# Graph-attention layer with layer norm in raw Bass: scratch output of the variance pass and PSUM bank numbers of the node-update epilogue

A Trainium2 kernel in raw Bass, reviewed for correctness before it was run.

## The reference

~~~python
import numpy as np
import jax
import jax.numpy as jnp
def _softmax(x, axis=-1):
    return jax.nn.softmax(x, axis=axis)
def _gelu(x):
    return jax.nn.gelu(x, approximate=True)
def _silu(x):
    return jax.nn.silu(x)
def _sigmoid(x):
    return jax.nn.sigmoid(x)
def _layernorm(x, axis=-1, eps=1e-05):
    m = jnp.mean(x, axis=axis, keepdims=True)
    v = jnp.var(x, axis=axis, keepdims=True)
    return (x - m) / jnp.sqrt(v + eps)
def _scatter_add(tgt, idx, src, axis=0):
    return tgt.at[idx].add(src)
def _segment_sum(src, seg, n):
    return jax.ops.segment_sum(src, seg, n)
kernel_name = 'mk_gnn_preln_d1_gnn_r64_c17fb7'
def setup_inputs(seed: int=0):
    np.random.seed(seed)
    _w = jnp.asarray
    def _rec_inputs():
        import jax
        import jax.numpy as jnp
        _gk = jax.random.key(seed)
        x = -0.0003929 + 0.9999 * jax.random.normal(jax.random.fold_in(_gk, 1), (256, 1024), jnp.float32)
        _s = jax.random.randint(jax.random.fold_in(_gk, 2), (4096,), 0, 256, jnp.int32)
        _d = jax.random.randint(jax.random.fold_in(_gk, 3), (4096,), 0, 256, jnp.int32)
        _loop = jnp.arange(256, dtype=jnp.int32)
        src = jnp.concatenate([_s, _d, _loop])
        dst = jnp.concatenate([_d, _s, _loop])
        _o = jnp.argsort(dst, stable=True)
        src = src[_o]
        dst = dst[_o]
        return (x, src, dst)
    x, src, dst = _rec_inputs()
    def _L0_gnn_setup():
        import jax, jax.numpy as jnp
        import numpy as np
        NH, NO = (64, 192)
        N = NH + NO
        E_HH, E_OO, E_HO = (128, 640, 256)
        E = E_HH + E_OO + E_HO
        D = 1024
        key = jax.random.key(seed)
        ks = jax.random.split(key, 12)
        w = lambda k, s: jax.random.normal(k, s, jnp.float32) * 0.02
        return {'n_f': jax.random.normal(ks[0], (N, D), jnp.float32), 'W_hh': w(ks[1], (2 * D, D)), 'b_hh': jnp.zeros((D,), jnp.float32), 'W_oo': w(ks[2], (2 * D, D)), 'b_oo': jnp.zeros((D,), jnp.float32), 'W_ho': w(ks[3], (2 * D, D)), 'b_ho': jnp.zeros((D,), jnp.float32), 'W_a': w(ks[4], (D, 1)), 'b_a': jnp.zeros((1,), jnp.float32), 'W_hn': w(ks[5], (2 * D, D)), 'b_hn': jnp.zeros((D,), jnp.float32), 'W_on': w(ks[6], (2 * D, D)), 'b_on': jnp.zeros((D,), jnp.float32), 'edge_src': jax.random.randint(ks[7], (E,), 0, N, jnp.int32), 'edge_dst': jax.random.randint(ks[8], (E,), 0, N, jnp.int32)}
    _L0_gnn_all = _L0_gnn_setup()
    _L0_gnn_in = {k: v for k, v in _L0_gnn_all.items() if k in ('W_hh', 'b_hh', 'W_oo', 'b_oo', 'W_ho', 'b_ho', 'W_a', 'b_a', 'W_hn', 'b_hn', 'W_on', 'b_on')}
    del _L0_gnn_all
    return {'x': x, 'src': src, 'dst': dst, 'L0_gnn_W_hh': _L0_gnn_in['W_hh'], 'L0_gnn_b_hh': _L0_gnn_in['b_hh'], 'L0_gnn_W_oo': _L0_gnn_in['W_oo'], 'L0_gnn_b_oo': _L0_gnn_in['b_oo'], 'L0_gnn_W_ho': _L0_gnn_in['W_ho'], 'L0_gnn_b_ho': _L0_gnn_in['b_ho'], 'L0_gnn_W_a': _L0_gnn_in['W_a'], 'L0_gnn_b_a': _L0_gnn_in['b_a'], 'L0_gnn_W_hn': _L0_gnn_in['W_hn'], 'L0_gnn_b_hn': _L0_gnn_in['b_hn'], 'L0_gnn_W_on': _L0_gnn_in['W_on'], 'L0_gnn_b_on': _L0_gnn_in['b_on']}
def reference(x, src, dst, L0_gnn_W_hh, L0_gnn_b_hh, L0_gnn_W_oo, L0_gnn_b_oo, L0_gnn_W_ho, L0_gnn_b_ho, L0_gnn_W_a, L0_gnn_b_a, L0_gnn_W_hn, L0_gnn_b_hn, L0_gnn_W_on, L0_gnn_b_on):
    import jax
    import jax.numpy as jnp
    def _L0_gnn_ref(n_f, W_hh, b_hh, W_oo, b_oo, W_ho, b_ho, W_a, b_a, W_hn, b_hn, W_on, b_on, edge_src, edge_dst):
        import jax, jax.numpy as jnp
        import numpy as np
        NH, NO = (64, 192)
        N = NH + NO
        E_HH, E_OO, E_HO = (128, 640, 256)
        E = E_HH + E_OO + E_HO
        D = 1024
        feat = jnp.concatenate([n_f[edge_src], n_f[edge_dst]], axis=1)
        e_hh = jax.nn.relu(feat[:E_HH] @ W_hh + b_hh)
        e_oo = jax.nn.relu(feat[E_HH:E_HH + E_OO] @ W_oo + b_oo)
        e_ho = jax.nn.relu(feat[E_HH + E_OO:] @ W_ho + b_ho)
        e_f = jnp.concatenate([e_hh, e_oo, e_ho], axis=0)
        logit = (e_f @ W_a + b_a)[:, 0]
        m = jax.lax.stop_gradient(jax.ops.segment_max(logit, edge_dst, num_segments=N))
        ex = jnp.exp(logit - m[edge_dst])
        den = jax.ops.segment_sum(ex, edge_dst, num_segments=N)
        alpha = ex / den[edge_dst]
        z_f = jax.ops.segment_sum(alpha[:, None] * n_f[edge_src], edge_dst, num_segments=N)
        nf2 = jnp.concatenate([n_f, z_f], axis=1)
        h_new = jax.nn.relu(nf2[:NH] @ W_hn + b_hn)
        o_new = jax.nn.relu(nf2[NH:] @ W_on + b_on)
        return jnp.concatenate([h_new, o_new], axis=0)
    h = jnp.maximum(_layernorm(x, axis=-1), 0.0)
    x = x + _L0_gnn_ref(h, L0_gnn_W_hh, L0_gnn_b_hh, L0_gnn_W_oo, L0_gnn_b_oo, L0_gnn_W_ho, L0_gnn_b_ho, L0_gnn_W_a, L0_gnn_b_a, L0_gnn_W_hn, L0_gnn_b_hn, L0_gnn_W_on, L0_gnn_b_on, src, dst)
    return x
_drawn_inputs = setup_inputs
def setup_inputs(seed=0):
    import zlib
    import numpy as np
    out = dict(_drawn_inputs(seed))
    spreads = {'L0_gnn_b_hh': (0.0, 2.0),
     'L0_gnn_b_oo': (0.0, 2.0),
     'L0_gnn_b_ho': (0.0, 0.8),
     'L0_gnn_b_hn': (0.0, 0.1),
     'L0_gnn_b_on': (0.0, 0.1)}
    factors = {'L0_gnn_W_hh': 21.779, 'L0_gnn_W_oo': 8.0, 'L0_gnn_W_ho': 8.0, 'L0_gnn_W_a': 8.0}
    for name, (base, spread) in spreads.items():
        noise = np.random.default_rng([zlib.crc32(name.encode()), seed]).standard_normal(out[name].shape)
        drawn = base * np.exp(spread * noise) if base else spread * noise
        out[name] = jnp.asarray(drawn.astype(out[name].dtype))
    for name, factor in factors.items():
        out[name] = (out[name] * factor).astype(out[name].dtype)
    return out
~~~

## The kernel before

This version failed with a data race:

~~~text
RaceCondition: Single-core race (core 0)
WRITE(biased) without proper synchronization with prior op WRITE(biased) which is Activation instruction #1, but this WRITE is only synchronized with Activation instructions through #0.
Prior Instruction I-466 : ACT Activation wait:S[sum_ready]>=1 out=[dt.float32@biased_set:[[2048, 128], [1, 1024]], dt.float32@stats_set+4:[[20, 128], [1, 1]]] in=[dt.float32@x_sb_set:[[2048, 128], [1, 1024]], dt.float32@stats_set+2:[[20, 128], [1, 1]], 1, 0] func=ActivationFunctionType.Square  update:S[sq_ready]++1
Current Instruction I-468 : ACT Activation wait:S[sum_ready]>=1 out=[dt.float32@biased_set:[[2048, 128], [1, 1024]], dt.float32@stats_set+5:[[20, 128], [1, 1]]] in=[dt.float32@x_sb_set+1024:[[2048, 128], [1, 1024]], dt.float32@stats_set+3:[[20, 128], [1, 1]], 1, 0] func=ActivationFunctionType.Square  update:S[sq_ready]++1
~~~

~~~python
from contextlib import ExitStack
import concourse.bass as bass
from concourse import mybir
ALU = mybir.AluOpType
ACT = mybir.ActivationFunctionType
AX = mybir.AxisListType
F32 = mybir.dt.float32
F32R = mybir.dt.float32r
I32 = mybir.dt.int32
P = 128
BANK = 512
EPS = 1e-5
ABSENT = -3.0e38
UNROLL = 4
RAW = 8
SPLIT = 2
def gnn_kernel(nc, x, src, dst, w_edge, b_edge, w_a, b_a, w_node, b_node, out, e_types, n_first):
    N, D = x.shape
    E = src.shape[0]
    NT = N // P
    KC = D // P
    ET = E // P
    HALVES = D // BANK
    first_tile = [sum(e_types[:i]) // P for i in range(len(e_types))]
    tiles_of = [e // P for e in e_types]
    NTYPE = len(e_types)
    assert N == 2 * P and D == 2 * BANK and all(e % P == 0 for e in e_types)
    ctx = ExitStack()
    with ctx:
        def sb(name, shape, dt=F32):
            return ctx.enter_context(nc.sbuf_tensor(name, shape, dt))
        def sem(name):
            return ctx.enter_context(nc.semaphore(name))
        x_sb = sb("x_sb", [P, NT, D])
        h_sb = sb("h_sb", [P, NT, D])
        nfT_hi = sb("nfT_hi", [P, 2 * KC, N], F32R)
        nfT_lo = sb("nfT_lo", [P, 2 * KC, N], F32R)
        w_raw = sb("w_raw", [P, RAW, D])
        w_hi = sb("w_hi", [P, SPLIT, D], F32R)
        w_lo = sb("w_lo", [P, SPLIT, D], F32R)
        table = sb("table", [P, 2, NT, 2, D], F32R)
        biased = sb("biased", [P, NT, D])
        bias = sb("bias", [P, 2, D])
        wa_row = sb("wa_row", [P, D])
        ba_col = sb("ba_col", [P, 1])
        junk = biased[:, 0, :]
        ids_rows_i = sb("ids_rows_i", [ET, 2, P], I32)
        ids_rows = sb("ids_rows", [ET, 2, P])
        ids = sb("ids", [P, 2, ET])
        iota_i = sb("iota_i", [P, N], I32)
        iota_row = sb("iota_row", [P, N])
        ident = sb("ident", [P, P])
        ident_r = sb("ident_r", [P, P], F32R)
        zeros_r = sb("zeros_r", [P, N], F32R)
        hot = sb("hot", [P, UNROLL, 4, N], F32R)
        hotT = sb("hotT", [P, 2, 4, P], F32R)
        logit = sb("logit", [P, UNROLL])
        stats = sb("stats", [P, 10, NT])
        pairs = sb("pairs", [P, NT, NTYPE, 2, N])
        shifted = sb("shifted", [P, NT, NTYPE * N])
        soft = sb("soft", [P, 3, NTYPE * N])
        small = sb("small", [P, 8, NT])
        alpha = sb("alpha", [P, NT, N])
        alphaT = sb("alphaT", [P, NT, N])
        out_sb = h_sb
        psum = ctx.enter_context(nc.psum_tensor("psum", [P, 8, BANK], F32))
        pz = [psum[:, 2 * b:2 * b + 2, :].rearrange("p a n -> p (a n)") for b in range(2)]
        p_pair = [psum[:, 4 + c, :] for c in range(NT)]
        p_tr = [psum[:, 6 + b, :] for b in range(2)]
        x_in = sem("x_in")
        ids_in = sem("ids_in")
        small_in = sem("small_in")
        bias_in = sem("bias_in")
        w_in = [sem(f"w_in{i}") for i in range(RAW)]
        consts = sem("consts")
        dve_step = sem("dve_step")
        act_step = sem("act_step")
        pool_step = sem("pool_step")
        ids_f = sem("ids_f")
        ids_T = sem("ids_T")
        ids_ready = sem("ids_ready")
        sum_ready = sem("sum_ready")
        sq_ready = sem("sq_ready")
        var_ready = sem("var_ready")
        std_ready = sem("std_ready")
        norm_ready = sem("norm_ready")
        h_ready = sem("h_ready")
        hT_done = sem("hT_done")
        hT_hi = sem("hT_hi")
        hT_lo = sem("hT_lo")
        hi_ready = sem("hi_ready")
        lo_ready = sem("lo_ready")
        chunk_used = sem("chunk_used")
        prod_done = sem("prod_done")
        tb_biased = sem("tb_biased")
        tb_hi = sem("tb_hi")
        tb_lo = sem("tb_lo")
        hot_ready = sem("hot_ready")
        tr_done = sem("tr_done")
        hotT_ready = sem("hotT_ready")
        gather_done = sem("gather_done")
        logit_ready = sem("logit_ready")
        shi_ready = sem("shi_ready")
        scaled_ready = sem("scaled_ready")
        scatter_done = sem("scatter_done")
        pairs_open = sem("pairs_open")
        pairs_ready = sem("pairs_ready")
        exp_bias = sem("exp_bias")
        exp_done = sem("exp_done")
        alpha_ready = sem("alpha_ready")
        alphaT_done = sem("alphaT_done")
        alphaT_ready = sem("alphaT_ready")
        z_done = sem("z_done")
        z_hi = sem("z_hi")
        z_lo = sem("z_lo")
        y_done = sem("y_done")
        y_biased = sem("y_biased")
        out_ready = sem("out_ready")
        out_saved = sem("out_saved")
        weights = list(w_edge) + list(w_node)
        CH = 2 * KC
        def row(v):
            return v.rearrange("(a d) -> a d", a=1).broadcast_to([P, v.shape[0]])
        def tiles(eng, first, count, step):
            rounds = count // UNROLL
            if rounds >= 2:
                with eng.Fori(0, rounds) as r:
                    for j in range(UNROLL):
                        step(r * UNROLL + (first + j), (first + j) % UNROLL)
            else:
                rounds = 0
            for t in range(first + rounds * UNROLL, first + count):
                step(t, t % UNROLL)
        block = ctx.enter_context(nc.Block())
        @block.sync
        def _(sp):
            sp.dma_start(x_sb[:, :, :], x.rearrange("(t p) d -> p t d", p=P)).then_inc(x_in, 16)
            def load(m, half, c, g):
                rows = weights[m][bass.ds(half * D + c * P, P), :]
                sp.dma_start(w_raw[:, c % RAW, :], rows).then_inc(w_in[c % RAW], 16)
            for m in range(len(weights)):
                def half_matrix(half, base):
                    for c in range(KC):
                        if not (isinstance(base, int) and base + c < RAW):
                            sp.wait_ge(lo_ready, base + (c + 1 - RAW))
                        load(m, half, c, None)
                if m == 0:
                    for half in range(2):
                        half_matrix(half, half * KC)
                else:
                    with sp.Fori(0, 2) as half:
                        half_matrix(half, half * KC + m * CH)
            sp.wait_ge(out_ready, 1)
            sp.dma_start(out[0:n_first, :], out_sb[0:n_first, 0, :]).then_inc(out_saved, 16)
            sp.wait_ge(out_ready, 3)
            sp.dma_start(out[n_first:P, :], out_sb[n_first:P, 0, :]).then_inc(out_saved, 16)
            sp.dma_start(out[P:N, :], out_sb[:, 1, :]).then_inc(out_saved, 16)
            sp.wait_ge(out_saved, 48)
        @block.gpsimd
        def _(pool):
            nc.gpsimd.dma_start(ids_rows_i[:, 0, :], src.rearrange("(t e) -> t e", e=P)).then_inc(ids_in, 16)
            nc.gpsimd.dma_start(ids_rows_i[:, 1, :], dst.rearrange("(t e) -> t e", e=P)).then_inc(ids_in, 16)
            nc.gpsimd.iota(iota_i[:, :], pattern=[[1, N]], base=0, channel_multiplier=0).then_inc(pool_step, 1)
            nc.gpsimd.memset(ident[:, :], 0.0).then_inc(pool_step, 1)
            nc.gpsimd.memset(zeros_r[:, :].bitcast(F32), 0.0).then_inc(consts, 1)
            pool.wait_ge(pool_step, 2)
            nc.gpsimd.affine_select(out=ident[:, :], in_=ident[:, :], compare_op=ALU.not_equal, fill=1.0, base=0,
                                    pattern=[[-1, P]], channel_multiplier=1).then_inc(consts, 1)
            nc.gpsimd.tensor_copy(iota_row[:, :], iota_i[:, :]).then_inc(consts, 1)
            pool.wait_ge(consts, 3)
            nc.gpsimd.tensor_copy(ident_r[:, :], ident[:, :]).then_inc(consts, 1)
            nc.gpsimd.dma_start(wa_row[:, :], row(w_a.rearrange("d a -> (d a)"))).then_inc(small_in, 16)
            nc.gpsimd.dma_start(ba_col[:, :], row(b_a)).then_inc(small_in, 16)
            nc.gpsimd.dma_start(bias[:, 1, :], row(b_node[0])).then_inc(small_in, 16)
            for m, b in enumerate(list(b_edge) + [b_node[1]]):
                if m:
                    pool.wait_ge(tb_biased, 2 * m)
                nc.gpsimd.dma_start(bias[:, 0, :], row(b)).then_inc(bias_in, 16)
        @block.scalar
        def _(act):
            for t in range(NT):
                act.wait_ge(sum_ready, 1)
                nc.scalar.activation(junk[:, :], x_sb[:, t, :], ACT.Square, bias=stats[:, 1, t:t + 1],
                                     accum_out=stats[:, 2, t:t + 1]).then_inc(sq_ready, 1)
            act.wait_ge(var_ready, 1)
            nc.scalar.activation(stats[:, 4, :], stats[:, 3, :], ACT.Sqrt).then_inc(std_ready, 1)
            act.wait_ge(norm_ready, 1)
            for t in range(NT):
                nc.scalar.activation(h_sb[:, t, :], x_sb[:, t, :], ACT.Relu, bias=stats[:, 9, t:t + 1],
                                     scale=stats[:, 8, t:t + 1]).then_inc(h_ready, 1)
            for k in range(0, KC, 2):
                act.wait_ge(hT_done, k // 2 + 1)
                nc.scalar.copy(nfT_hi[:, k:k + 2, :].rearrange("p k n -> p (k n)"),
                               psum[:, 4 + k // 2, :]).then_inc(hT_hi, 1)
            def high_parts(half_index, first):
                for c in range(KC):
                    act.wait_ge(w_in[c % RAW], half_index * 16 + 16)
                    if not (first and c < SPLIT):
                        act.wait_ge(chunk_used, half_index * KC + (c + 1 - SPLIT))
                    nc.scalar.copy(w_hi[:, c % SPLIT, :], w_raw[:, c % RAW, :]).then_inc(hi_ready, 1)
            def transposed(t, q):
                b = q % 2
                act.wait_ge(tr_done, t + 1)
                if not (isinstance(t, int) and t < 2):
                    act.wait_ge(gather_done, t - 1)
                nc.scalar.copy(hotT[:, b, :, :].rearrange("p c e -> p (c e)"), p_tr[b]).then_inc(hotT_ready, 1)
            for m in range(NTYPE):
                for end in range(2):
                    s = 2 * m + end
                    high_parts(s, s == 0)
                    act.wait_ge(tb_biased, s + 1)
                    for t in range(NT):
                        if s >= 2 and s % 2 == 0 and t == 0:
                            act.wait_ge(gather_done, first_tile[m])
                        nc.scalar.copy(table[:, end, t, 0, :], biased[:, t, :]).then_inc(tb_hi, 1)
                tiles(act, first_tile[m], tiles_of[m], transposed)
                act.wait_ge(scatter_done, first_tile[m] + tiles_of[m])
                for c in range(NT):
                    nc.scalar.copy(pairs[:, c, m, :, :].rearrange("p a n -> p (a n)"), p_pair[c]).then_inc(pairs_ready, 1)
            high_parts(2 * NTYPE, False)
            for c in range(NT):
                act.wait_ge(exp_bias, 1)
                nc.scalar.activation(shifted[:, c, :], shifted[:, c, :], ACT.Exp,
                                     bias=small[:, 1, c:c + 1]).then_inc(exp_done, 1)
            act.wait_ge(alphaT_done, 1)
            nc.scalar.copy(alphaT[:, :, :].rearrange("p c n -> p (c n)"), psum[:, 0, :]).then_inc(alphaT_ready, 1)
            for k in range(0, KC, 2):
                act.wait_ge(z_done, k // 2 + 1)
                nc.scalar.copy(nfT_hi[:, KC + k:KC + k + 2, :].rearrange("p k n -> p (k n)"),
                               psum[:, 4 + k // 2, :]).then_inc(z_hi, 1)
            for i in range(1, 4):
                high_parts(2 * NTYPE + i, False)
        @block.vector
        def _(dve):
            step = [0]
            def own(ins):
                step[0] += 1
                ins.then_inc(dve_step, 1)
                dve.wait_ge(dve_step, step[0])
            dve.wait_ge(ids_in, 32)
            nc.vector.tensor_copy(ids_rows[:, :, :], ids_rows_i[:, :, :]).then_inc(ids_f, 1)
            dve.wait_ge(x_in, 16)
            own(nc.vector.tensor_reduce(stats[:, 0, :], x_sb[:, :, :], AX.X, ALU.add))
            nc.vector.tensor_scalar(stats[:, 1, :], stats[:, 0, :], -1.0 / D, None, ALU.mult).then_inc(sum_ready, 1)
            dve.wait_ge(ids_T, 1)
            nc.vector.tensor_copy(ids[:, :, :], p_tr[0][:, 0:2 * ET].rearrange("p (a t) -> p a t", a=2)).then_inc(ids_ready, 1)
            dve.wait_ge(sq_ready, NT)
            nc.vector.tensor_scalar(stats[:, 3, :], stats[:, 2, :], 1.0 / D, EPS, ALU.mult, ALU.add).then_inc(var_ready, 1)
            dve.wait_ge(std_ready, 1)
            own(nc.vector.reciprocal(stats[:, 5, :], stats[:, 4, :]))
            own(nc.vector.tensor_tensor(stats[:, 6, :], stats[:, 5, :], stats[:, 5, :], ALU.mult))
            own(nc.vector.tensor_tensor(stats[:, 7, :], stats[:, 6, :], stats[:, 3, :], ALU.mult))
            own(nc.vector.tensor_scalar(stats[:, 6, :], stats[:, 7, :], -0.5, 1.5, ALU.mult, ALU.add))
            own(nc.vector.tensor_tensor(stats[:, 8, :], stats[:, 5, :], stats[:, 6, :], ALU.mult))
            nc.vector.tensor_tensor(stats[:, 9, :], stats[:, 8, :], stats[:, 1, :], ALU.mult).then_inc(norm_ready, 1)
            for k in range(0, KC, 2):
                dve.wait_ge(hT_hi, k // 2 + 1)
                nc.vector.tensor_tensor(nfT_lo[:, k:k + 2, :].rearrange("p k n -> p (k n)"), psum[:, 4 + k // 2, :],
                                        nfT_hi[:, k:k + 2, :].rearrange("p k n -> p (k n)").bitcast(F32),
                                        ALU.subtract).then_inc(hT_lo, 1)
            def low_parts(half_index, first):
                for c in range(KC):
                    dve.wait_ge(hi_ready, half_index * KC + (c + 1))
                    nc.vector.tensor_tensor(w_lo[:, c % SPLIT, :], w_raw[:, c % RAW, :],
                                            w_hi[:, c % SPLIT, :].bitcast(F32), ALU.subtract).then_inc(lo_ready, 1)
            def one_hots(t, q):
                if not (isinstance(t, int) and t < UNROLL):
                    dve.wait_ge(scatter_done, t + (1 - UNROLL))
                for end in range(2):
                    ins = nc.vector.tensor_scalar(hot[:, q, 2 + end, :], iota_row[:, :],
                                                  ids[:, end, bass.ds(t, 1)], None, ALU.is_equal)
                ins.then_inc(hot_ready, 1)
            def logits(t, q):
                b = q % 2
                dve.wait_ge(gather_done, t + 1)
                nc.vector.scalar_tensor_tensor(out=junk[:, :], in0=pz[b], scalar=0.0, in1=wa_row[:, :], op0=ALU.max,
                                               op1=ALU.mult, accum_out=logit[:, q:q + 1]).then_inc(logit_ready, 1)
                dve.wait_ge(logit_ready, t + 1)
                nc.vector.tensor_scalar(hot[:, q, 1, :], hot[:, q, 2, :].bitcast(F32), logit[:, q:q + 1], None,
                                        ALU.mult).then_inc(shi_ready, 1)
                dve.wait_ge(shi_ready, t + 1)
                nc.vector.scalar_tensor_tensor(out=hot[:, q, 0, :], in0=hot[:, q, 2, :].bitcast(F32),
                                               scalar=logit[:, q:q + 1], in1=hot[:, q, 1, :].bitcast(F32),
                                               op0=ALU.mult, op1=ALU.subtract).then_inc(scaled_ready, 1)
            for m in range(NTYPE):
                first, count = first_tile[m], tiles_of[m]
                for end in range(2):
                    s = 2 * m + end
                    low_parts(s, s == 0)
                    dve.wait_ge(bias_in, 16 * (m + 1))
                    dve.wait_ge(prod_done, s + 1)
                    if s:
                        dve.wait_ge(tb_hi, NT * s)
                    for t in range(NT):
                        made = psum[:, 4 * end + 2 * t:4 * end + 2 * t + 2, :].rearrange("p a n -> p (a n)")
                        if end:
                            ins = nc.vector.tensor_tensor(biased[:, t, :], made, bias[:, 0, :], ALU.add)
                        else:
                            ins = nc.vector.tensor_copy(biased[:, t, :], made)
                    ins.then_inc(tb_biased, 1)
                    dve.wait_ge(tb_biased, s + 1)
                    for t in range(NT):
                        dve.wait_ge(tb_hi, NT * s + t + 1)
                        nc.vector.tensor_tensor(table[:, end, t, 1, :], biased[:, t, :],
                                                table[:, end, t, 0, :].bitcast(F32), ALU.subtract).then_inc(tb_lo, 1)
                if m == 0:
                    dve.wait_ge(ids_ready, 1)
                    dve.wait_ge(small_in, 48)
                one_hots(first, first % UNROLL)
                def step_tile(t, q):
                    one_hots(t + 1, (q + 1) % UNROLL)
                    logits(t, q)
                if count > 1:
                    tiles(dve, first, count - 1, step_tile)
                logits(first + count - 1, (first + count - 1) % UNROLL)
            low_parts(2 * NTYPE, False)
            dve.wait_ge(pairs_ready, NT * NTYPE)
            total = [pairs[:, c, :, 0, :] for c in range(NT)]
            count_ = [pairs[:, c, :, 1, :] for c in range(NT)]
            def by_type(a):
                return a.rearrange("p (m n) -> p m n", m=NTYPE)
            work = [by_type(soft[:, i, :]) for i in range(3)]
            for c in range(NT):
                own(nc.vector.tensor_scalar(work[0], count_[c], 1.0, None, ALU.max))
                own(nc.vector.reciprocal(work[1], work[0]))
                own(nc.vector.tensor_tensor(work[2], total[c], work[1], ALU.mult))
                own(nc.vector.tensor_scalar(work[0], count_[c], 0.0, ABSENT, ALU.is_equal, ALU.mult))
                own(nc.vector.scalar_tensor_tensor(out=by_type(shifted[:, c, :]), in0=work[2], scalar=ba_col[:, 0:1],
                                                   in1=work[0], op0=ALU.add, op1=ALU.add))
                own(nc.vector.tensor_reduce(small[:, 0, c:c + 1], shifted[:, c, :], AX.X, ALU.max))
            nc.vector.tensor_scalar(small[:, 1, :], small[:, 0, :], -1.0, None, ALU.mult).then_inc(exp_bias, 1)
            for c in range(NT):
                dve.wait_ge(exp_done, c + 1)
                own(nc.vector.scalar_tensor_tensor(out=work[0], in0=by_type(shifted[:, c, :]), scalar=1.0,
                                                   in1=count_[c], op0=ALU.mult, op1=ALU.mult,
                                                   accum_out=small[:, 2, c:c + 1]))
                own(nc.vector.tensor_scalar(small[:, 3, c:c + 1], small[:, 2, c:c + 1], 0.5, None, ALU.max))
                own(nc.vector.reciprocal(small[:, 4, c:c + 1], small[:, 3, c:c + 1]))
                own(nc.vector.tensor_tensor(soft[:, 1, 0:N], soft[:, 0, 0:N], soft[:, 0, N:2 * N], ALU.add))
                own(nc.vector.tensor_tensor(soft[:, 2, 0:N], soft[:, 1, 0:N], soft[:, 0, 2 * N:3 * N], ALU.add))
                nc.vector.tensor_scalar(alpha[:, c, :], soft[:, 2, 0:N], small[:, 4, c:c + 1], None,
                                        ALU.mult).then_inc(alpha_ready, 1)
            for k in range(0, KC, 2):
                dve.wait_ge(z_hi, k // 2 + 1)
                nc.vector.tensor_tensor(nfT_lo[:, KC + k:KC + k + 2, :].rearrange("p k n -> p (k n)"),
                                        psum[:, 4 + k // 2, :],
                                        nfT_hi[:, KC + k:KC + k + 2, :].rearrange("p k n -> p (k n)").bitcast(F32),
                                        ALU.subtract).then_inc(z_lo, 1)
            def finish(i, rows, t, banks, n):
                if i:
                    dve.wait_ge(bias_in, 16 * (NTYPE + 1))
                dve.wait_ge(y_done, i + 1)
                own(nc.vector.tensor_tensor(junk[rows, :], psum[rows, banks:banks + 2, :].rearrange("p a n -> p (a n)"),
                                            bias[rows, 1 - i, :], ALU.add))
                nc.vector.scalar_tensor_tensor(out=out_sb[rows, t, :], in0=junk[rows, :], scalar=0.0,
                                               in1=x_sb[rows, t, :], op0=ALU.max, op1=ALU.add).then_inc(out_ready, 1)
                dve.wait_ge(out_ready, n + 1)
            low_parts(2 * NTYPE + 1, False)
            low_parts(2 * NTYPE + 2, False)
            finish(0, slice(0, n_first), 0, 0, 0)
            low_parts(2 * NTYPE + 3, False)
            finish(1, slice(n_first, P), 0, 2, 1)
            finish(1, slice(0, P), 1, 4, 2)
        @block.tensor
        def _(pe):
            pe.wait_ge(ids_f, 1)
            pe.wait_ge(consts, 4)
            for end in range(2):
                ins = nc.tensor.transpose(p_tr[0][:, end * ET:(end + 1) * ET], ids_rows[:, end, :], ident[0:ET, 0:ET])
            ins.then_inc(ids_T, 1)
            pe.wait_ge(h_ready, NT)
            for k in range(0, KC, 2):
                if k == 4:
                    pe.wait_ge(ids_ready, 1)
                for j in range(2):
                    for t in range(NT):
                        ins = nc.tensor.transpose(psum[:, 4 + k // 2, j * N + t * P:j * N + (t + 1) * P],
                                                  h_sb[:, t, (k + j) * P:(k + j + 1) * P], ident[:, :])
                ins.then_inc(hT_done, 1)
            pe.wait_ge(hT_lo, KC // 2)
            def chunk(s, c, outs, k):
                pe.wait_ge(lo_ready, s * KC + c + 1)
                for first_bank, nodes, m_rows in outs:
                    for part, w in ((nfT_hi, w_hi), (nfT_hi, w_lo), (nfT_lo, w_hi)):
                        for h in range(HALVES):
                            ins = nc.tensor.matmul(psum[0:m_rows, first_bank + h, :], part[:, k, nodes],
                                                   w[:, c % SPLIT, h * BANK:(h + 1) * BANK],
                                                   start=(outs_open[0] and part is nfT_hi and w is w_hi),
                                                   stop=(outs_close[0] and part is nfT_lo))
                ins.then_inc(chunk_used, 1)
                return ins
            outs_open, outs_close = [False], [False]
            def product(s, outs, ks):
                for c in range(KC):
                    outs_open[0] = ks[c] == 0
                    outs_close[0] = ks[c] == last_k[0]
                    chunk(s, c, outs, ks[c])
            last_k = [KC - 1]
            def transposes(t, q):
                b = q % 2
                pe.wait_ge(hot_ready, t + 1)
                if not (isinstance(t, int) and t < 2):
                    pe.wait_ge(hotT_ready, t - 1)
                for end in range(2):
                    for c in range(NT):
                        j = 2 * end + c
                        ins = nc.tensor.transpose(p_tr[b][:, j * P:(j + 1) * P].bitcast(F32R),
                                                  hot[:, q, 2 + end, c * P:(c + 1) * P], ident_r[:, :])
                ins.then_inc(tr_done, 1)
            def gather(t, q):
                b = q % 2
                pe.wait_ge(hotT_ready, t + 1)
                if not (isinstance(t, int) and t < 2):
                    pe.wait_ge(logit_ready, t - 1)
                n = 0
                for end in range(2):
                    for c in range(NT):
                        for part in range(2):
                            for h in range(HALVES):
                                ins = nc.tensor.matmul(pz[b][:, h * BANK:(h + 1) * BANK], hotT[:, b, 2 * end + c, :],
                                                       table[:, end, c, part, h * BANK:(h + 1) * BANK],
                                                       start=(n == 0), stop=(n == 7))
                            n += 1
                ins.then_inc(gather_done, 1)
            def scatter(t, q):
                pe.wait_ge(scaled_ready, t + 1)
                for c in range(NT):
                    lhs = hot[:, q, 3, c * P:(c + 1) * P]
                    nc.tensor.matmul(p_pair[c], lhs, hot[:, q, 1:3, :].rearrange("p a n -> p (a n)"),
                                     start=False, stop=False, skip_group_check=True)
                    ins = nc.tensor.matmul(p_pair[c][:, 0:N], lhs, hot[:, q, 0, :],
                                           start=False, stop=False, skip_group_check=True)
                ins.then_inc(scatter_done, 1)
            for m in range(NTYPE):
                first, count = first_tile[m], tiles_of[m]
                for end in range(2):
                    s = 2 * m + end
                    if m and end == 0:
                        pe.wait_ge(logit_ready, first)
                    if m and end == 1:
                        pe.wait_ge(pairs_ready, NT * m)
                        pe.wait_ge(hotT_ready, first)
                    product(s, [(4 * end + 2 * t, slice(t * P, (t + 1) * P), P) for t in range(NT)], list(range(KC)))
                    pe.wait_ge(chunk_used, (s + 1) * KC)
                    pe.sem_inc(prod_done, 1)
                pe.wait_ge(tb_lo, 2 * NT * (m + 1))
                for c in range(NT):
                    for i in range(BANK // N):
                        nc.tensor.matmul(p_pair[c][:, i * N:(i + 1) * N], zeros_r[:, 0:P], zeros_r[:, :],
                                         start=(i == 0), stop=False, skip_group_check=True)
                transposes(first, first % UNROLL)
                if count > 1:
                    transposes(first + 1, (first + 1) % UNROLL)
                gather(first, first % UNROLL)
                def step_tile(t, q):
                    transposes(t + 1, (q + 1) % UNROLL)
                    gather(t, q)
                    scatter(t - 1, (q - 1) % UNROLL)
                if count > 2:
                    tiles(pe, first + 1, count - 2, step_tile)
                last = first + count - 1
                if count > 1:
                    gather(last, last % UNROLL)
                    scatter(last - 1, (last - 1) % UNROLL)
                scatter(last, last % UNROLL)
            pe.wait_ge(logit_ready, ET)
            last_k[0] = 2 * KC - 1
            first_out = [(2, slice(0, n_first), n_first)]
            product(2 * NTYPE, first_out, list(range(KC)))
            pe.wait_ge(alpha_ready, NT)
            for s_tile in range(NT):
                for c in range(NT):
                    ins = nc.tensor.transpose(psum[:, 0, s_tile * N + c * P:s_tile * N + (c + 1) * P],
                                              alpha[:, c, s_tile * P:(s_tile + 1) * P], ident[:, :])
            ins.then_inc(alphaT_done, 1)
            pe.wait_ge(alphaT_ready, 1)
            pe.wait_ge(pairs_ready, NT * NTYPE)
            for k in range(KC):
                for s_tile in range(NT):
                    ins = nc.tensor.matmul(psum[:, 4 + k // 2, (k % 2) * N:(k % 2 + 1) * N],
                                           h_sb[:, s_tile, k * P:(k + 1) * P], alphaT[:, s_tile, :],
                                           start=(s_tile == 0), stop=(s_tile == NT - 1))
                if k % 2:
                    ins.then_inc(z_done, 1)
            pe.wait_ge(z_lo, KC // 2)
            product(2 * NTYPE + 1, first_out, list(range(KC, 2 * KC)))
            pe.wait_ge(chunk_used, (2 * NTYPE + 2) * KC)
            pe.sem_inc(y_done, 1)
            second_out = [(4, slice(0, P), P), (6, slice(P, N), P)]
            product(2 * NTYPE + 2, second_out, list(range(KC)))
            product(2 * NTYPE + 3, second_out, list(range(KC, 2 * KC)))
            pe.wait_ge(chunk_used, (2 * NTYPE + 4) * KC)
            pe.sem_inc(y_done, 1)
_INS = ["x", "src", "dst", "L0_gnn_W_hh", "L0_gnn_b_hh", "L0_gnn_W_oo", "L0_gnn_b_oo", "L0_gnn_W_ho", "L0_gnn_b_ho",
        "L0_gnn_W_a", "L0_gnn_b_a", "L0_gnn_W_hn", "L0_gnn_b_hn", "L0_gnn_W_on", "L0_gnn_b_on"]
def kernel(**inputs):
    import numpy as _np
    import concourse.bacc as _bacc
    from concourse import mybir as _mybir
    from concourse.bass_utils import run_bass_kernel_spmd as _run
    nc = _bacc.Bacc("TRN2", target_bir_lowering=False, num_devices=1)
    arrays, ap = {}, {}
    for name in _INS:
        a = _np.ascontiguousarray(inputs[name])
        arrays[f"in_{name}"] = a
        ap[name] = nc.dram_tensor(f"in_{name}", a.shape, _mybir.dt.from_np(a.dtype), kind="ExternalInput").ap()
    shape = tuple(inputs["x"].shape)
    out = nc.dram_tensor("out_0", shape, _mybir.dt.float32, kind="ExternalOutput").ap()
    e_hh, e_oo = 128, 640
    w = lambda n: ap[f"L0_gnn_{n}"]
    gnn_kernel(nc, ap["x"], ap["src"], ap["dst"], [w("W_hh"), w("W_oo"), w("W_ho")], [w("b_hh"), w("b_oo"), w("b_ho")],
               w("W_a"), w("b_a"), [w("W_hn"), w("W_on")], [w("b_hn"), w("b_on")], out,
               [e_hh, e_oo, inputs["src"].shape[0] - e_hh - e_oo], 64)
    r = _run(nc, [arrays], core_ids=[0])
    return r.results[0]["out_0"]
~~~

## The change

The kernel normalises the node features and projects them through per-type edge weights in split float32r precision. It gathers edge logits with one-hot matmuls, scatters them into a dense destination-by-source table, takes the softmax there and applies the node update with a residual. The change gives each of the two variance passes on the Scalar engine its own half of `biased` as throwaway output, so neither overwrites the other. It also makes the three `finish` calls read the PSUM banks that the node products write: 2–3 for the first 64 nodes, 4–5 and 6–7 for the rest.

~~~diff
--- before.py
+++ after.py
@@ -179,9 +179,9 @@
         @block.scalar
         def _(act):
             for t in range(NT):
                 act.wait_ge(sum_ready, 1)
-                nc.scalar.activation(junk[:, :], x_sb[:, t, :], ACT.Square, bias=stats[:, 1, t:t + 1],
+                nc.scalar.activation(biased[:, t, :], x_sb[:, t, :], ACT.Square, bias=stats[:, 1, t:t + 1],
                                      accum_out=stats[:, 2, t:t + 1]).then_inc(sq_ready, 1)
             act.wait_ge(var_ready, 1)
             nc.scalar.activation(stats[:, 4, :], stats[:, 3, :], ACT.Sqrt).then_inc(std_ready, 1)
             act.wait_ge(norm_ready, 1)
@@ -356,12 +356,12 @@
                                                in1=x_sb[rows, t, :], op0=ALU.max, op1=ALU.add).then_inc(out_ready, 1)
                 dve.wait_ge(out_ready, n + 1)
             low_parts(2 * NTYPE + 1, False)
             low_parts(2 * NTYPE + 2, False)
-            finish(0, slice(0, n_first), 0, 0, 0)
+            finish(0, slice(0, n_first), 0, 2, 0)
             low_parts(2 * NTYPE + 3, False)
-            finish(1, slice(n_first, P), 0, 2, 1)
-            finish(1, slice(0, P), 1, 4, 2)
+            finish(1, slice(n_first, P), 0, 4, 1)
+            finish(1, slice(0, P), 1, 6, 2)
         @block.tensor
         def _(pe):
             pe.wait_ge(ids_f, 1)
             pe.wait_ge(consts, 4)
~~~

## The check

The check is the build for the chip, then a run in the instruction-level simulator with its race detector on. The run must end, and the outputs must be finite and agree with the reference within bounds. The ways it can end:

A. it passes
B. a data race: two accesses to the same memory (SBUF, PSUM or DRAM) that nothing orders, a PSUM bank conflict among them
C. a semaphore race: a wait that different increments can meet, or an increment or clear that is not ordered with a wait and can change what the wait sees
D. deadlock or hang: instructions wait on each other for ever, whether the build finds the cycle, the simulator stops, or the run times out
E. NaN or inf turns up in an output or on the way
F. wrong values: finite, but they differ from the reference by more than the check allows
G. a read of memory that was never written or still holds another tile's data, or an access out of bounds
H. the build refuses the kernel: no space, an operand or instruction that the hardware rules do not allow, or a check of the builder such as low-precision accumulation
I. the chip stops the program with an error

## The review, before the run

Sizes: E = 8448, ET = 66, types of 1, 5 and 60 tiles, first tiles 0, 1, 6, and ten weight halves of eight chunks.

**Variance scratch.** The Square passes now write `biased[:, 0, :]` and `biased[:, 1, :]`, with `accum_out` in separate `stats` columns, so they share no bytes. The next writer of `biased` is the Vector engine at s = 0, after `dve.wait_ge(sq_ready, NT)`, which covers both.

**Epilogue banks.** `first_out` is bank 2 with 64 rows, and `finish(0, ..., 0, 2, 0)` reads rows 0–63 of banks 2–3. `second_out` puts nodes 0–127 in banks 4–5 and 128–255 in 6–7; the other calls read rows 64–127 of 4–5 and all of 6–7. `y_done` follows waits on `chunk_used` of 64 and 80, the ends of products 7 and 9. Product 8 runs in banks 4–7 while `finish(0)` reads 2–3.

**Same-engine hazards** (the detector wants order even within the Scalar or the Vector engine).
- `biased` is read by the `tb_lo` subtraction at s and rewritten at s+1. `prod_done` s+2 implies the low parts of s+1, which follow that subtraction. `tb_hi` covers the Scalar reads.
- `junk` is rewritten by each `logits`; each waits on its own `logit_ready`. The first one in a type waits on `gather_done`, behind the PE's `tb_lo` wait.
- `w_hi` and `w_lo` slots: `chunk_used` at half*8+c-1 means chunk c-2 is finished, and that chunk had waited on `lo_ready`.
- `hot` and `logit` slots at t wait for `scatter_done` t-3, so tile t-4 is finished, including its `scaled_ready` instruction.
- `hot[:, q, 2]` is read by `logits` after `gather_done`, which chains back to `hot_ready`.
- Softmax scratch uses `own`; the unwaited alpha write reads `soft[:, 2]`, next written several `own` waits later.
- `iota_row` reaches the Vector engine through `ids_T`, since the PE waited for `consts` 4.

**PSUM reuse.** Banks 0–3 at even s wait for `logit_ready` at the type's first tile. Banks 4–7 at odd s wait for `pairs_ready` and `hotT_ready`. The id transpose in bank 6 is released by `ids_ready` at k == 4. Gather, transposes and the zeroing of `p_pair` follow `tb_lo` 4, 8, 12. The z matmuls in banks 4–7 wait for six `pairs_ready`, and the last gather waited for `hotT_ready` 66. Product 8 follows `z_lo`.

**DMA semaphores.** Each `w_in` has one DMA in flight, because a reload waits for the slot's previous `lo_ready`. `bias_in` is serialised by `tb_biased` 2m. `ids_in`, `small_in` and `out_saved` are waited for only at their full totals of 32, 48 and 48.

**Progress.** PE step t needs one-hot t+1, which needs logits t-1 and scatter t-3, both issued earlier. The loops cover 60 tiles on Scalar, 59 plus a last one on Vector, and 58 plus two ends on PE. Each slot's modulo matches t because the loop advances by four. The tail has no cycle: `low_parts(8)` needs product 8, which waits for no `finish`.

**Values.** Repeated edges of one type and node pair share a logit, so total/count with a count-weighted softmax is exact. Absent entries stay finite near -3e38 and their exponential is 0. Self loops keep the denominator at least 1. Bias rows, weight halves and the residual match the reference, and high/low splits protect the large logits.

**Least trust.** `p_pair` is zeroed with `start=(i == 0)` and a second matmul without start in the same bank. The Trainium skill's PSUM page says a first matmul clears the written bits of the whole 2 KiB bank in the quadrants it writes, so the second overwrites and scatter then accumulates. The long chains of indirect ordering come next. The edit changes no shape class, and the earlier version was already built and simulated.

Chances: A 0.79, B 0.07, C 0.02, D 0.02, E 0.02, F 0.05, G 0.01, H 0.01, I 0.01.

Forecast: A

## The result

The version passed the check.

## Why

The earlier run fixes the first half of the change. Its report sets two Activation writes against each other, `WRITE(biased) without proper synchronization with prior op WRITE(biased)`. The second was ordered only "through #0" on its own engine. Both Square passes wrote `biased[:, 0, :]` through `junk`, and the only wait between them, `act.wait_ge(sum_ready, 1)`, did not wait for the first pass.

Now the output is `biased[:, t, :]`, so the two writes share no bytes and need no order. The accumulator outputs were already apart, at `stats_set+4` and `stats_set+5`. The next writer of `biased` is the Vector engine at s = 0, behind `dve.wait_ge(sq_ready, NT)`. A wait for one increment there would let the next Vector instruction read `stats[:, 2, :]` before the second Square has written its column (not run).

The second half follows from the output lists. `first_out = [(2, slice(0, n_first), n_first)]` fills rows 0–63 of banks 2–3. `second_out` puts nodes 0–127 in banks 4–5 and nodes 128–255 in banks 6–7. The calls now read 2, 4 and 6.

With the old numbers, the first call would have read the transposed alpha in bank 0 and a gather result in bank 1. The second would have read rows 64–127 of banks 2–3, which the node product never writes. The third would have read nodes 0–127 in place of 128–255. By the code that gives wrong values; no run shows it.

`finish` starts only after `dve.wait_ge(y_done, i + 1)`. The PE raises `y_done` after waiting for 64 and 80 on `chunk_used`, the ends of products 7 and 9. Product 8 may still be writing banks 4–7 while `finish(0)` reads 2–3, so they share no bank; product 9 needs `low_parts(2 * NTYPE + 3, False)`, which comes after that call.

`prod_done` and `y_done` come from `pe.sem_inc`, which is attached to no matmul. The Trainium skill's "PSUM — Partial Sum Buffer" page says an increment on a sequencer instruction can fire while a matmul is in flight. `pe.wait_ge(chunk_used, (s + 1) * KC)` closes that gap, because the last matmul of each chunk raises `chunk_used`. Without that wait, the copy out of PSUM could meet a running matmul (not run).

`junk` serves all three `finish` calls. The first write in each is ordered by `own`, and the read by `dve.wait_ge(out_ready, n + 1)`. Dropping that last wait would leave the third call's write of rows 0–127 unordered against the second call's read of rows 64–127 (not run).

The banks of `p_pair` are zeroed behind `pe.wait_ge(tb_lo, 2 * NT * (m + 1))`, counts 4, 8 and 12. `start=(i == 0)` clears the written bits of the whole bank, so the second zero matmul overwrites. With no start at all, zeros would be added to the old product values and the pair sums would begin from them (not run).

The slot counts hold. The one-hots of tile t wait for `scatter_done` t-3, so tile t-4, the previous user of the slot, is finished. The copy of `hotT` for tile t waits for `gather_done` t-1, so tile t-2 has been gathered.

The pass covers the whole kernel at once. It does not show which waits were needed, how close the values came to the bounds, or what each half of the change would do alone.

## On a chip

No chip run is shown. The Trainium skill's "ScalarE: Activation LUTs" page says Exp and Sqrt are table approximations with loose error budgets, and nothing shown says whether the simulator models those errors. The code refines the reciprocal square root with one correction step but uses Exp as it comes.

## The review in hindsight

The forecast was right. Two steps decided it: matching the three `finish` calls to `first_out` and `second_out` bank by bank, and finding `dve.wait_ge(sq_ready, NT)` between the two scratch writes and the next writer of `biased`. The slot counts for `hot` and the accounts of PSUM reuse also stand.

One support was weaker than stated: "the earlier version was already built and simulated". The only output shown from that version is a race report at the second Square pass. Nothing shown says that the simulation got further or that any value was compared. The old bank numbers in `finish` would have given wrong outputs by the code, so that version vouched for no value in the epilogue, only for a build that went through.

The review also did not say why `prod_done`, raised by a bare `pe.sem_inc`, may serve as a completion signal for the copies out of PSUM. The `chunk_used` wait in front of it is the answer; the review cited such a wait only for `y_done`.

## What to carry to other kernels

An output that nobody reads is still a write: two instructions on one engine other than the PE that throw results into the same scratch need a wait for the first one's completion or an explicit drain between them, or separate memory. When scratch is split, check the next writer of every part, and that its wait counts all the earlier ones. Where an epilogue names PSUM banks by number, compare each number and row range with the list that the producing matmuls use. A run that stopped at a race says nothing of the values that the code behind it would give.
